# Attention start-up schedule: spacing of the early row-max, query and shift steps, two-head shift groups for the first batch, and a three-slot less_max buffer

A Trainium2 kernel in raw Bass, reviewed for correctness before it was run.

## The reference

~~~python
import numpy as np
import jax
import jax.numpy as jnp
def _softmax(x, axis=-1):
    return jax.nn.softmax(x, axis=axis)
def _gelu(x):
    return jax.nn.gelu(x, approximate=True)
def _silu(x):
    return jax.nn.silu(x)
def _sigmoid(x):
    return jax.nn.sigmoid(x)
def _layernorm(x, axis=-1, eps=1e-05):
    m = jnp.mean(x, axis=axis, keepdims=True)
    v = jnp.var(x, axis=axis, keepdims=True)
    return (x - m) / jnp.sqrt(v + eps)
def _scatter_add(tgt, idx, src, axis=0):
    return tgt.at[idx].add(src)
def _segment_sum(src, seg, n):
    return jax.ops.segment_sum(src, seg, n)
kernel_name = 'mk_seq_preln_d1_jaxref_r8_549cf1'
def setup_inputs(seed: int=0):
    np.random.seed(seed)
    _w = jnp.asarray
    def _L0_attn_setup():
        import jax, jax.numpy as jnp
        import numpy as np
        EPS = 1e-05
        HEADS = 16
        DIM_HEAD = 64
        SCALE = DIM_HEAD ** (-0.5)
        def _layernorm(x, g, b):
            mu = jnp.mean(x, axis=-1, keepdims=True)
            var = jnp.var(x, axis=-1, keepdims=True)
            return (x - mu) * jax.lax.rsqrt(var + EPS) * g + b
        key = jax.random.key(seed)
        ks = jax.random.split(key, 4)
        b, n, dim = (2, 256, 128)
        inner = HEADS * DIM_HEAD
        x = jax.random.normal(ks[0], (b, n, dim), dtype=jnp.float32)
        Wq = jax.random.normal(ks[1], (dim, inner), dtype=jnp.float32) * dim ** (-0.5)
        Wkv = jax.random.normal(ks[2], (dim, 2 * DIM_HEAD), dtype=jnp.float32) * dim ** (-0.5)
        Wo = jax.random.normal(ks[3], (inner, dim), dtype=jnp.float32) * inner ** (-0.5)
        return {'x': x, 'ln1_g': jnp.ones((dim,), jnp.float32), 'ln1_b': jnp.zeros((dim,), jnp.float32), 'Wq': Wq, 'Wkv': Wkv, 'Wo': Wo, 'ln2_g': jnp.ones((dim,), jnp.float32), 'ln2_b': jnp.zeros((dim,), jnp.float32)}
    _L0_attn_in = _L0_attn_setup()
    def _L0_ffn_setup():
        import jax, jax.numpy as jnp
        import numpy as np
        H = 128
        F = 512
        E = 8
        TOP_K = 2
        B, S = (1, 256)
        key = jax.random.key(seed)
        k0, k1, k2, k3 = jax.random.split(key, 4)
        hidden_states = jax.random.normal(k0, (B, S, H), dtype=jnp.float32)
        gate_w = jax.random.normal(k1, (E, H), dtype=jnp.float32) * 0.02
        gate_up_w = jax.random.normal(k2, (E, 2 * F, H), dtype=jnp.float32) * 0.02
        down_w = jax.random.normal(k3, (E, H, F), dtype=jnp.float32) * 0.02
        return {'hidden_states': hidden_states, 'gate_w': gate_w, 'gate_up_w': gate_up_w, 'down_w': down_w}
    _L0_ffn_in = _L0_ffn_setup()
    _d = {'L0_attn_x': _L0_attn_in['x'], 'L0_attn_ln1_g': _L0_attn_in['ln1_g'], 'L0_attn_ln1_b': _L0_attn_in['ln1_b'], 'L0_attn_Wq': _L0_attn_in['Wq'], 'L0_attn_Wkv': _L0_attn_in['Wkv'], 'L0_attn_Wo': _L0_attn_in['Wo'], 'L0_attn_ln2_g': _L0_attn_in['ln2_g'], 'L0_attn_ln2_b': _L0_attn_in['ln2_b'], 'L0_ffn_gate_w': _L0_ffn_in['gate_w'], 'L0_ffn_gate_up_w': _L0_ffn_in['gate_up_w'], 'L0_ffn_down_w': _L0_ffn_in['down_w']}
    _x0 = _d['L0_attn_x']
    _d['L0_attn_x'] = jax.random.normal(jax.random.fold_in(jax.random.key(seed), 1), (4, 512, 128), dtype=_x0.dtype)
    del _x0
    return _d
def reference(L0_attn_x, L0_attn_ln1_g, L0_attn_ln1_b, L0_attn_Wq, L0_attn_Wkv, L0_attn_Wo, L0_attn_ln2_g, L0_attn_ln2_b, L0_ffn_gate_w, L0_ffn_gate_up_w, L0_ffn_down_w):
    def _L0_attn_ref(x, ln1_g, ln1_b, Wq, Wkv, Wo, ln2_g, ln2_b):
        import jax, jax.numpy as jnp
        import numpy as np
        EPS = 1e-05
        HEADS = 16
        DIM_HEAD = 64
        SCALE = DIM_HEAD ** (-0.5)
        def _layernorm(x, g, b):
            mu = jnp.mean(x, axis=-1, keepdims=True)
            var = jnp.var(x, axis=-1, keepdims=True)
            return (x - mu) * jax.lax.rsqrt(var + EPS) * g + b
        b, n, dim = x.shape
        xn = _layernorm(x, ln1_g, ln1_b)
        q = xn @ Wq
        kv = xn @ Wkv
        k, v = jnp.split(kv, 2, axis=-1)
        q = q.reshape(b, n, HEADS, DIM_HEAD).transpose(0, 2, 1, 3) * SCALE
        sim = jnp.einsum('bhid,bjd->bhij', q, k)
        attn = jax.nn.softmax(sim.astype(jnp.float32), axis=-1).astype(x.dtype)
        out = jnp.einsum('bhij,bjd->bhid', attn, v)
        out = out.transpose(0, 2, 1, 3).reshape(b, n, HEADS * DIM_HEAD)
        return _layernorm(out @ Wo, ln2_g, ln2_b)
    def _L0_ffn_ref(hidden_states, gate_w, gate_up_w, down_w):
        import jax, jax.numpy as jnp
        import numpy as np
        H = 128
        F = 512
        E = 8
        TOP_K = 2
        B, S = (1, 256)
        b, s, h = hidden_states.shape
        x = hidden_states.reshape(-1, h)
        router_logits = x @ gate_w.T
        probs = jax.nn.softmax(router_logits.astype(jnp.float32), axis=-1)
        topw, sel = jax.lax.top_k(probs, TOP_K)
        topw = topw / jnp.sum(topw, axis=-1, keepdims=True)
        topw = topw.astype(x.dtype)
        combine = jnp.sum(jax.nn.one_hot(sel, E, dtype=x.dtype) * topw[..., None], axis=1)
        gu = jnp.einsum('th,efh->etf', x, gate_up_w)
        gate, up = (gu[..., :F], gu[..., F:])
        hact = up * jax.nn.gelu(gate, approximate=False)
        expert_out = jnp.einsum('etf,ehf->eth', hact, down_w)
        out = jnp.einsum('eth,te->th', expert_out, combine)
        return out.reshape(b, s, h)
    x = L0_attn_x
    x = x + _L0_attn_ref(_layernorm(x, axis=-1), L0_attn_ln1_g, L0_attn_ln1_b, L0_attn_Wq, L0_attn_Wkv, L0_attn_Wo, L0_attn_ln2_g, L0_attn_ln2_b)
    x = x + _L0_ffn_ref(_layernorm(x, axis=-1), L0_ffn_gate_w, L0_ffn_gate_up_w, L0_ffn_down_w)
    return x
_drawn_inputs = setup_inputs
def setup_inputs(seed=0):
    import zlib
    import numpy as np
    out = dict(_drawn_inputs(seed))
    spreads = {'L0_attn_ln1_g': (1.0, 0.2),
     'L0_attn_ln1_b': (0.0, 0.1),
     'L0_attn_ln2_g': (1.0, 0.2),
     'L0_attn_ln2_b': (0.0, 0.1)}
    factors = {'L0_ffn_gate_w': 8.0, 'L0_ffn_gate_up_w': 8.0, 'L0_ffn_down_w': 8.0}
    for name, (base, spread) in spreads.items():
        noise = np.random.default_rng([zlib.crc32(name.encode()), seed]).standard_normal(out[name].shape)
        drawn = base * np.exp(spread * noise) if base else spread * noise
        out[name] = jnp.asarray(drawn.astype(out[name].dtype))
    for name, factor in factors.items():
        out[name] = (out[name] * factor).astype(out[name].dtype)
    return out
~~~

## The kernel before

This version passed the check below.

Parts that the change does not touch are left out, as marked.

~~~python
from contextlib import ExitStack
import concourse.bass as bass
from concourse import mybir
F32 = mybir.dt.float32
F32R = mybir.dt.float32r
U32 = mybir.dt.uint32
ALU = mybir.AluOpType
ACT = mybir.ActivationFunctionType
AX_X = mybir.AxisListType.X
P = 128
HEADS = 16
DH = 64
EPS = 1e-5
UH = 8
UP = UH // 2
JT = 4
TOP_K = 2
Q_SLOTS = 10
SUM_SLOTS = 6
RAW_SLOTS = 5
SPREAD = 32
LOW_ROW = 32
def attention_schedule(units):
    slots, lead = UH * JT, MAX_LEAD
    placed = []
    def place(slot, order, kind, u, a):
        placed.append((slot, order, (kind, u, a)))
    for n, kind in enumerate(IN_STEPS):
        place(FIRST_V_AT if kind in ("V", "VC") else -1000 + n, 4, kind, 0, 0)
        for b in range(1, units // 2):
            place(2 * slots * (b - 1) + IN_AT[n] + (LATER if b == 1 else 0), 4, kind, b, 0)
    for b in range(units // 2 - 1):
        at, lag = (AFTER_AT, 2) if b < units // 2 - 2 else (LATE_AFTER_AT, 0.25)
        for n, kind in enumerate(AFTER_STEPS):
            place(2 * slots * (b + 1) + at[n], 4, kind, b, 0)
        for n in range(TOP_K * JT if b < units // 2 - 2 else EARLY_SENDS):
            place(2 * slots * (b + 1) + at[AFTER_STEPS.index("PLACE")] + lag * n, 4.5, "SEND", b, n)
    for pair in range(units * UP):
        u, p = divmod(pair, UP)
        at = (-30, -11, *FIRST_Q_AT)[pair] if pair < 4 else 8 * pair - 19 - lead
        place(at, 3, "Q", u, p)
        place(at + 1, 3, "QHI", u, p)
        place(-8 if pair == 1 else at + 1, 4, "QLO", u, p)
        for jt in range(JT):
            place(8 * pair + PV_AT[jt], 2, "PV", u, p * JT + jt)
        place(8 * pair + PV_AT[-1] + 1, 1, "RAW", u, p)
    for n in range(units * slots):
        u, a = divmod(n, slots)
        place(n, 0, "EXP", u, a)
        place(n - 15 if n < 12 else (n - 12) // 2 if n < 32 else n - 16 - lead, 1, "MAX", u, a)
    for n, (head, _) in enumerate(shifts(units)):
        place(FIRST_SHIFT_AT[n] if n < 2 else JT * head - lead + 1, 3, "SHIFT", n, 0)
    for u in range(units):
        after = slots * (u + 1)
        if u < units - 1:
            place(after + SUM_AT[0], 5, "SUM", u, 0)
            place(after + SUM_AT[1], 5, "SUM", u, 1)
            for n, kind in enumerate(RECIP_STEPS):
                place(after + RECIP_AT[n], 5, kind, u, 0)
            for c in range(UP):
                place(after + NORM_AT[c], 5, "NORM", u, c)
                place(after + NORM_AT[c] + OUT_LAG, 5, "OUT", u, c)
        else:
            for c, at in enumerate(LAST_SUM_AT):
                place(after + at, 6, "SUM", u, c)
            for n, (kind, a) in enumerate(LAST_STEPS):
                place(after + LAST_SUM_AT[1] + 1, 9 + n, kind, u, a)
    return [step for _, _, step in sorted(placed, key=lambda entry: entry[:2])]
MAX_LEAD = 6
IN_STEPS = ("STAT0", "APPLY0", "XT", "XL", "K", "KL", "V", "VC")
IN_AT = (5, 13, 17, 17, 21, 22, 25, 26)
AFTER_AT = (29, 30, 33, 45, 51, 52, 54, 54, 55, 57, 58, 60, 61, 63, 65, 67, 69, 84, 88, 92, 95)
LATE_AFTER_AT = (29, 30, 33, 40, 45, 47, 48, 48, 49, 50, 52, 53, 54, 54.5, 55, 55, 56, 58, 59, 60, 61)
PV_AT = (6, 8, 9, 11)
NORM_AT = (14, 17, 19, 22)
OUT_LAG = 5
RECIP_STEPS = ("SUMS", "SPREAD", "RECIP", "GATHER")
RECIP_AT = (6, 6, 9, 9)
SUM_AT = (-7, 5)
LAST_SUM_AT = (-7, 4)
LAST_STEPS = (("SUMS", 0), ("SPREAD", 0), ("RECIP", 0), ("GATHER", 0), ("NORM", 0), ("NORM", 1), ("OUT", 0),
              ("NORM", 2), ("OUT", 1), ("NORM", 3), ("OUT", 2), ("OUT", 3))
FIRST_Q_AT = (-3, 3)
FIRST_SHIFT_AT = (-7.5, 2)
FIRST_V_AT = 5
LATER = 8
VECTOR_HEADS = (7,)
WQ_PAIRS = (0, 1, 2, 4, 8)
BUSY = {"start": 20, "K": 8, "MAX": 5, "V": 3, "rows": 1}
def shifts(units):
    return [(0, 2), (2, 2)] + [(head, 4) for head in range(4, units * UH, 4)]
EXPERTS = 8
SLOT = P
ROW = P + 2
NOWHERE = 1 << 20
LIST_TILES = (9, 8)
FIRST_TILES = sum(LIST_TILES)
RAW_TILES = 6
EARLY_ROWS = 2
OPEN = 3
EARLY_SENDS = 0
AFTER_STEPS = ("YT", "YSTAT", "YADD", "XSTAT", "XNORM", "X3T", "LOGIT", "CHOOSE0", "CHOOSE1", "CHOOSE2",
               "CHOOSE3", "CHOOSE4", "CHOOSE5", "CHOOSE6", "CHOOSE7", "RANK", "PLACE", "LIST0", "LIST1", "LIST2", "LIST3")
def kernel_body(nc, x, ln1_g, ln1_b, wq, wkv, wo, ln2_g, ln2_b, gate_wT, gate_upT, downT,
                              eye, head_rows, sum_rows, low_parts, lower, out):
    NB, S, D = x.shape
    T = NB * S
    TPB = S // P
    E = gate_wT.shape[1]
    F = gate_upT.shape[2] // 2
    FC = F // P
    UNITS = NB * HEADS // UH
    PAIRS = HEADS // 2
    SCALE = float(DH) ** -0.5
    assert D == P and S == 4 * P and JT == TPB and UNITS == 2 * NB
    x_t = x.rearrange("b (p t) d -> b p t d", t=TPB)
    out_t = out.rearrange("b (p t) d -> b p t d", t=TPB)
    sorted_rows = nc.dram_tensor("sorted_rows", [(E + 1) * T, ROW], F32).ap()
    parts = nc.dram_tensor("parts", [TOP_K * T, P], F32).ap()
    NT = (TOP_K * T + E * (SLOT - 1)) // SLOT
    REST = NT - FIRST_TILES
    JS = T // SLOT
    for count, batches in ((LIST_TILES[0], NB - 2), (FIRST_TILES, NB - 1)):
        assert count * SLOT < TOP_K * batches * S - E * (SLOT - 1) + SLOT
    LB = NB - 1
    OLD_TILES = TOP_K * LB * S // SLOT + E - 1
    FILLS = (E + 1) * T // S
    steps = attention_schedule(UNITS)
    shift_heads = shifts(UNITS)
    first_heads = [head for head, _ in shift_heads]
    last_unit = UNITS - 1
    with ExitStack() as whole:
        def sb(stack, name, shape, dt=F32):
            return stack.enter_context(nc.sbuf_tensor(name, shape, dt))
        def ps(stack, name, shape):
            return stack.enter_context(nc.psum_tensor(name, shape, F32))
        def sem(name):
            return whole.enter_context(nc.semaphore(name))
# ... lines 139 to 208 left out
        y_ps = ps(whole, "y_ps", [P, S])
        assert (NB - 1) % 2 == 1 and E == EXPERTS and S % SLOT == 0
        half_set = sem("half_set")
        idle_set = sem("idle_set")
# ... lines 213 to 244 left out
        def tile_in(k):
            return k if k < FIRST_TILES else FIRST_TILES + (k - FIRST_TILES) // 2
        def tiles_with(k):
            return sum(tile_in(n) == tile_in(k) for n in range(NT))
        count = {"dve": 0, "pool": 0, "ln": 0, "ln_pool": 0, "ln_dve": 0}
        def link(dve, ins):
# ... lines 251 to 506 left out
        def list_tiles(dve, kind, n):
# ... lines 508 to 537 left out
            if kind == "LIST3":
                set_list(dve, first, count)
        def set_list(dve, first, count):
            link(dve, nc.vector.tensor_scalar(tile_j[:, 0:count], tile_j[:, 0:count], float(JS - 1), float(SLOT), ALU.min,
                                              ALU.mult))
# ... lines 543 to 546 left out
            nc.vector.tensor_copy(tile_at[:, 0, at], tile_e[:, 0:count])
            nc.vector.tensor_copy(tile_at[:, 1, at], tile_j[:, 0:count]).then_inc(tiles_ready, 1)
        def list_rest(dve, kind):
            links = [P, REST, 2 * E]
            if kind == "LIST0":
                link(dve, nc.vector.tensor_reduce(more[:, :], steps_more[:, :, :], AX_X, ALU.add))
                link(dve, nc.vector.tensor_reduce(starts[:, E:2 * E], steps_old[:, :, :], AX_X, ALU.add))
                link(dve, nc.vector.tensor_copy(starts[:, 0:E], begun[:, 0:E]))
                link(dve, nc.vector.memset(starts[:, 2 * E:2 * E + 1], 0.0))
                link(dve, nc.vector.tensor_tensor(lengths[:, 0:E], starts[:, E:2 * E], starts[:, 0:E], ALU.subtract))
                link(dve, nc.vector.tensor_tensor(lengths[:, E:2 * E], more[:, :], starts[:, E:2 * E], ALU.subtract))
                for n in range(2):
                    other = lengths[:, n * E:(n + 1) * E].unsqueeze(1).broadcast_to([P, E, E])
                    link(dve, nc.vector.tensor_tensor(cmp[:, n, :, :], other, tri[:, :, :], ALU.mult))
                    link(dve, nc.vector.tensor_reduce(ends[:, n * E:(n + 1) * E], cmp[:, n, :, :], AX_X, ALU.add))
                link(dve, nc.vector.tensor_tensor(ends[:, :], ends[:, :], lengths[:, :], ALU.add))
                link(dve, nc.vector.tensor_tensor(ends[:, E:2 * E], ends[:, E:2 * E],
                                                  ends[:, E - 1:E].broadcast_to([P, E]), ALU.add))
            if kind == "LIST1":
                link(dve, nc.vector.tensor_tensor(passed[:, :, :], ends[:, :].unsqueeze(1).broadcast_to(links),
                                                  places[:, :].unsqueeze(2).broadcast_to(links), ALU.is_le))
                link(dve, nc.vector.tensor_reduce(tile_e[:, :], passed[:, :, :], AX_X, ALU.add))
                link(dve, nc.vector.tensor_tensor(jumps[:, :], starts[:, 1:2 * E + 1], starts[:, 0:2 * E], ALU.subtract))
                link(dve, nc.vector.tensor_tensor(jumps[:, :], lengths[:, :], jumps[:, :], ALU.subtract))
                link(dve, nc.vector.tensor_scalar(second[:, :], tile_e[:, :], float(E) - 0.5, float(-E), ALU.is_gt, ALU.mult))
                link(dve, nc.vector.tensor_tensor(tile_e[:, :], tile_e[:, :], second[:, :], ALU.add))
            if kind == "LIST2":
                link(dve, nc.vector.tensor_tensor(passed[:, :, :], passed[:, :, :],
                                                  jumps[:, :].unsqueeze(1).broadcast_to(links), ALU.mult))
                link(dve, nc.vector.tensor_reduce(tile_j[:, :], passed[:, :, :], AX_X, ALU.add))
                link(dve, nc.vector.tensor_tensor(tile_j[:, :], places[:, :], tile_j[:, :], ALU.subtract))
                link(dve, nc.vector.tensor_tensor(tile_j[:, :], tile_j[:, :], starts[:, 0:1].broadcast_to([P, REST]),
# ... lines 579 to 586 left out
        def load_rows(sp, k, dst):
            at = sp.value_load(tile_at[0:1, 1, k:k + 1], min_val=0, max_val=(E + 1) * T - SLOT)
            sp.dma_start(dst, sorted_rows[bass.ds(at, SLOT), :]).then_inc(xs_in[tile_in(k)], 16)
        names = """wkv_in wq_in wo_in ones_set wkv_split wq_split headsel_set
            x_turned xnT_sb xh_ready xl_ready k_mm kh_ready kl_ready v_mm v_ready
            q_mm q_hi q_lo q_top max_mm max_done mrow_ready score_mm exp_done
            pv_mm raw_ready prob_folded head_sum sum_mm recip_done norm_mm ao_ready
            out_mm sums_copied spread_in rhl_in hs_in""".split()
        (wkv_in, wq_in, wo_in, ones_set, wkv_split, wq_split, headsel_set,
         x_turned, xnT_sb, xh_ready, xl_ready, k_mm, kh_ready, kl_ready, v_mm, v_ready,
         q_mm, q_hi, q_lo, q_top, max_mm, max_done, mrow_ready, score_mm, exp_done,
         pv_mm, raw_ready, prob_folded, head_sum, sum_mm, recip_done, norm_mm, ao_ready,
         out_mm, sums_copied, spread_in, rhl_in, hs_in) = [sem(n) for n in names]
        def vector_sums(head):
            return head // UH == last_unit and head % UH in VECTOR_HEADS
        gpsimd_heads = [h for h in range(UNITS * UH) if not vector_sums(h)]
        vector_heads = [h for h in range(UNITS * UH) if vector_sums(h)]
        vec_sum = sem("vec_sum")
        def sums_done(eng, heads):
# ... lines 606 to 625 left out
        def tail_sync(sp, kind, u):
# ... lines 627 to 633 left out
            if kind == "GATHER":
# ... lines 635 to 637 left out
                else:
                    sp.wait_ge(consts_set, 1)
                for part in range(2):
                    sp.dma_start(rhl[part * LOW_ROW:part * LOW_ROW + UH, :].bitcast(F32),
                                 halves[:, part, :].bitcast(F32)).then_inc(rhl_in, 16)
        def tail_scalar(act, kind, u, a):
            if kind == "SUMS":
# ... lines 645 to 648 left out
            if kind == "RAW":
# ... lines 650 to 653 left out
                nc.scalar.activation(raw[:, k % RAW_SLOTS, :], pv_ps[:, :], ACT.Copy).then_inc(raw_ready, 1)
            if kind == "OUT" and (u * UP + a) % PAIRS == PAIRS - 1:
                b = (u * UP + a) // PAIRS
                act.wait_ge(out_mm, PAIRS * (b + 1))
# ... lines 658 to 662 left out
        def tail_tensor(pe, kind, u, a):
            b = u // 2
            if kind == "SUM":
                k = 2 * u + a
                sums_done(pe, 4 * (k + 1))
                if a == 0 and u >= 1:
                    pe.wait_ge(ao_ready, u * UP)
                for i in range(4):
# ... lines 671 to 682 left out
            if kind == "OUT":
# ... lines 684 to 686 left out
                if k == 0:
                    pe.wait_ge(wo_in, 16)
                if c == 0 and b >= 1:
                    pe.wait_ge(y_ready, b)
                nc.tensor.matmul(y_ps[:, :], wof[:, c, :], ao[:, k % 2, :], start=c == 0,
                                 stop=c == PAIRS - 1).then_inc(out_mm, 1)
        last_pv = max(n for n, step in enumerate(steps) if step[0] == "PV")
        tail_steps = [step for step in steps[last_pv:] if step[0] in ("RAW", *RECIP_STEPS, "NORM", "OUT")]
        assert all(step in tail_steps or step[0] in ("PV", "SUM") for step in steps[last_pv:])
        steps = [step for step in steps if step not in tail_steps]
        with ExitStack() as att:
            q_hl = sb(att, "q_hl", [P, Q_SLOTS, S], F32R)
            q_hm = sb(att, "q_hm", [P, Q_SLOTS, S], F32R)
            xh = sb(att, "xh", [P, 2, S], F32R)
            xl = sb(att, "xl", [P, 2, S], F32R)
            wqh = sb(att, "wqh", [P, HEADS * DH], F32R)
            wql = sb(att, "wql", [P, HEADS * DH], F32R)
            gcol = sb(att, "gcol", [P, 1])
            bcol = sb(att, "bcol", [P, 1])
            xn = x3
            xnT = z[:, :, :].rearrange("p t d -> p (t d)")
            khh = sb(att, "khh", [P, 2, S], F32R)
            kly = sb(att, "kly", [P, 2, S], F32R)
            v = sb(att, "v", [P, 2, TPB, DH])
            wkh = sb(att, "wkh", [P, P], F32R)
            wkl = sb(att, "wkl", [P, P], F32R)
            wvh = sb(att, "wvh", [P, DH], F32R)
            wvl = sb(att, "wvl", [P, DH], F32R)
            less_max = sb(att, "less_max", [P, 2, 32], F32R)
            mrow = sb(att, "mrow", [32, 2, P], F32R)
            prob = sb(att, "prob", [P, 4, JT, S])
            fold = sb(att, "fold", [P, 2, S])
            blank = raw_w[:, 0:TPB * ROW].rearrange("p (t c) -> p t c", c=ROW)
            idle_rows = q_hm[:, Q_SLOTS - 1, :]
            wq_raw = prob[:, 0, 0:2, :].rearrange("p a s -> p (a s)")
            wk_raw = prob[:, 1, 0, 0:P]
            wv_raw = prob[:, 1, 0, P:P + DH]
            hs_raw = raw[:, RAW_SLOTS - 1, :].rearrange("p (u n) -> p u n", n=P)
            max_ps = ps(att, "max_ps", [P, 2, S])
            s_ps = ps(att, "s_ps", [P, 2, S])
            blank_set = sem("blank_set")
            mrow_in = [sem(f"mrow_in{n}") for n in range(2)]
            def rows_came(eng, n):
                eng.wait_ge(mrow_in[n % 2], 16 * sum(heads // 2 for _, heads in shift_heads[n % 2:n + 1:2]))
            def k_bank(b):
                return pv_ps if b == 0 else q_ps
            block = att.enter_context(nc.Block())
            @block.sync
            def _(sp):
                sp.dma_start(x1[:, 0:TPB, :], x_t[0]).then_inc(x1_in[0], 16)
# ... lines 737 to 743 left out
                sp.dma_start(wq_raw, wq).then_inc(wq_in, 16)
                sp.dma_start(wof[:, :, :], wo.rearrange("(c p) n -> p c n", p=P)).then_inc(wo_in, 16)
                for half in range(2):
                    for part in range(2):
                        row = part * LOW_ROW + half * UH // 2
                        sp.dma_start(hs_raw[row:row + UH // 2, :, :],
                                     head_rows[half + 2 * part:P:32, :, :]).then_inc(hs_in, 16)
                for b in range(1, NB):
                    sp.dma_start(x1[:, b * TPB:(b + 1) * TPB, :], x_t[b]).then_inc(x1_in[b], 16)
                for dst, src in ((g2[:, :], ln2_g.partition_broadcast(P)), (b2[:, :], ln2_b.partition_broadcast(P)),
                                 (gw[:, :], gate_wT), (tri[:, :, :], lower)):
                    sp.dma_start(dst, src).then_inc(consts2_in, 16)
                for kind, u, a in steps:
                    tail_sync(sp, kind, u)
                    if kind == "SHIFT":
                        head, heads = shift_heads[u]
                        sp.wait_ge(mrow_ready, u + 1)
                        if head >= Q_SLOTS:
                            sp.wait_ge(score_mm, (head + heads - Q_SLOTS) * JT)
                        for h in range(0, heads, 2):
                            slot = (head + h) % Q_SLOTS
                            first = (head % 4 + h) * JT
                            sp.dma_start(q_hm[DH:DH + 1, slot:slot + 2, :].bitcast(F32),
                                         mrow[first:first + 2 * JT, u % 2, :].bitcast(F32)).then_inc(mrow_in[u % 2], 16)
                        if u == 0:
                            sp.wait_ge(blank_set, 1)
                        for n in range(4 * u, min(4 * u + 4, FILLS)):
                            sp.dma_start(sorted_rows[n * S:(n + 1) * S, :].rearrange("(p r) c -> p r c", r=TPB),
                                         blank[:, :, :]).then_inc(rows_filled, 16)
                    if kind == "V" and u == NB - 1:
                        sp.wait_ge(rows_filled, 16 * FILLS)
                        for e in range(E):
                            load_gate_up(sp, e)
                sp.wait_ge(tiles_ready, 1)
                sp.wait_ge(rows_sent, 16 * TOP_K * TPB * (LB - 1))
                for k in range(EARLY_ROWS):
                    load_rows(sp, k, xs_early[:, k, :])
            @block.gpsimd
            def _(pool):
                nc.gpsimd.memset(idle_rows.bitcast(F32), 0.0).then_inc(idle_set, 1)
                nc.gpsimd.memset(minus_half[:, :], -0.5).then_inc(half_set, 1)
                pool.wait_ge(half_set, 1)
                def split(raw_ap, high, low, done):
# ... lines 787 to 803 left out
                for kind, u, a in steps:
                    if kind == "STAT0":
                        ln_rsqrt(pool, twice=True)
                    if kind == "STAT0" and u == 0:
                        pool.wait_ge(wkv_in, 48)
                        split(wk_raw, wkh[:, :], wkl[:, :], wkv_split)
                        split(wv_raw, wvh[:, :], wvl[:, :], wkv_split)
                        pool.wait_ge(wq_in, 16)
                        for first, end in zip(WQ_PAIRS, WQ_PAIRS[1:]):
                            part = slice(first * P, end * P)
                            split(wq_raw[:, part], wqh[:, part], wql[:, part], wq_split)
                    if kind == "Q":
                        k = u * UP + a
# ... lines 817 to 820 left out
                        if k == 0:
                            link_pool(pool, nc.gpsimd.memset(headsel[:, :, :].bitcast(F32), 0.0))
                            link_pool(pool, nc.gpsimd.memset(rhl[:, :].bitcast(F32), 0.0))
                            pool.wait_ge(hs_in, 64)
                            for part in range(2):
                                held = slice(part * LOW_ROW, part * LOW_ROW + UH)
                                nc.gpsimd.tensor_scalar(headsel[held, :, :], hs_raw[held, :, :], 1.0, 1.0, ALU.mult,
                                                        ALU.mult).then_inc(headsel_set, 1)
                                pool.wait_ge(headsel_set, part + 1)
                            set_constants(pool)
                    if kind == "EXP" and a % JT == JT - 1:
                        head = u * UH + a // JT
                        if not vector_sums(head):
                            done = gpsimd_heads.index(head)
# ... lines 835 to 842 left out
                            nc.gpsimd.tensor_tensor(psums[:, head % SUM_SLOTS, :], fold[:, 0, :], fold[:, 1, :],
                                                    ALU.add).then_inc(head_sum, 1)
                    if kind == "XL" and u >= 1:
                        pool.wait_ge(xh_ready, u + 1)
                        nc.gpsimd.tensor_tensor(xl[:, u % 2, :], xnT[:, :], xh[:, u % 2, :].bitcast(F32),
                                                ALU.subtract).then_inc(xl_ready, 1)
                    if (kind, u) == ("YT", 0) or (kind == "VC" and u >= 1):
                        add_offset(pool, u)
                    if kind in AFTER_STEPS:
# ... lines 852 to 855 left out
            def _(dve):
                nc.vector.memset(kly[DH:DH + 1, :, :].bitcast(F32), 1.0).then_inc(ones_set, 1)
                link(dve, nc.vector.memset(less_max[:, :, :].bitcast(F32), 0.0))
                for kind, u, a in steps:
                    b = u
# ... lines 861 to 869 left out
                    if kind == "XT":
# ... lines 871 to 876 left out
                        nc.vector.tensor_scalar(xnT[:, :], q_ps[:, :], gcol[:, :], bcol[:, :], ALU.mult,
                                                ALU.add).then_inc(xnT_sb, 1)
                    if kind == "XL" and b == 0:
                        dve.wait_ge(xh_ready, 1)
                        nc.vector.tensor_tensor(xl[:, 0, :], xnT[:, :], xh[:, 0, :].bitcast(F32),
                                                ALU.subtract).then_inc(xl_ready, 1)
                    if kind == "KL":
                        dve.wait_ge(kh_ready, b + 1)
                        nc.vector.tensor_tensor(kly[0:DH, b % 2, :], k_bank(b)[0:DH, :],
                                                khh[0:DH, b % 2, :].bitcast(F32),
                                                ALU.subtract).then_inc(kl_ready, 1)
                    if kind == "QLO":
                        for hd in range(2):
                            h = 2 * (u * UP + a) + hd
                            dve.wait_ge(q_hi, h + 1)
                            nc.vector.tensor_tensor(q_hl[DH:P, h % Q_SLOTS, :], q_ps[DH * hd:DH * hd + DH, :],
                                                    q_hl[0:DH, h % Q_SLOTS, :].bitcast(F32),
                                                    ALU.subtract).then_inc(q_lo, 1)
                    if kind == "MAX":
                        k = u * UH * JT + a
                        head, it = divmod(k, JT)
                        group, i = divmod(head, 4)
                        dve.wait_ge(max_mm, k + 1)
                        col = i * JT + it
                        if i == 0 and it == 0 and group >= 2:
                            dve.wait_ge(mrow_ready, group)
                        if head == 2 and it == 0:
                            dve.wait_ge(mrow_ready, 1)
                        nc.vector.tensor_reduce(less_max[:, group % 2, col:col + 1], max_ps[:, k % 2, :], AX_X,
                                                ALU.max, negate=True).then_inc(max_done, 1)
                    if kind == "SHIFT":
                        head, heads = shift_heads[u]
                        group = head // 4
                        dve.wait_ge(max_done, (head + heads) * JT)
                        if u >= 2:
                            rows_came(dve, u - 2)
                        for n in range(P // 32):
                            part = slice(32 * n, 32 * n + 32)
                            last = nc.vector.transpose(mrow[:, u % 2, part].bitcast(F32),
                                                       less_max[part, group % 2, :].bitcast(F32))
                        last.then_inc(mrow_ready, 1)
                    if kind == "EXP" and a % JT >= 1 and vector_sums(u * UH + a // JT):
                        head, jt = u * UH + a // JT, a % JT
                        total = psums[:, head % SUM_SLOTS, :]
                        if jt == 1:
                            dve.wait_ge(sum_mm, (head - SUM_SLOTS) // 4 + 1)
                        dve.wait_ge(exp_done, head * JT + jt + 1)
                        added = nc.vector.tensor_tensor(total, prob[:, head % 4, 0, :] if jt == 1 else total,
                                                        prob[:, head % 4, jt, :], ALU.add)
                        if jt < JT - 1:
                            link(dve, added)
                        else:
                            added.then_inc(vec_sum, 1)
                    tail_vector(dve, kind, u, a)
                    if kind in AFTER_STEPS:
                        after_vector(dve, kind, b, q_ps)
            @block.scalar
            def _(act):
                for kind, u, a in steps:
                    b = u
                    if kind == "APPLY0":
# ... lines 938 to 961 left out
                    if kind == "EXP":
                        k = u * UH * JT + a
                        head, jt = divmod(k, JT)
                        act.wait_ge(score_mm, k + 1)
                        if k == 0:
                            act.wait_ge(wkv_split, 2)
                            act.wait_ge(wq_split, len(WQ_PAIRS) - 1)
                            act.wait_ge(headsel_set, 2)
                        elif head >= 4 and jt == 0:
                            act.wait_ge(pv_mm, (head - 4) // 2 + 1)
                            if vector_sums(head - 4):
# ... lines 973 to 981 left out
            def _(pe):
                def product(dst, wh, wl, mh, ml, start, stop):
                    nc.tensor.matmul(dst, wh, mh, start=start, stop=False, skip_group_check=True)
                    nc.tensor.matmul(dst, wl, mh, start=False, stop=False, skip_group_check=True)
                    return nc.tensor.matmul(dst, wh, ml, start=False, stop=stop, skip_group_check=True)
                def bank_read(kind, u, a):
                    if kind in AFTER_STEPS:
                        return after_bank_read(kind, u)
                    return {"XT": (xnT_sb, u + 1), "K": (kl_ready, u + 1), "V": (v_ready, u + 1),
                            "Q": (q_lo, 2 * (u * UP + a + 1))}[kind]
                def keep_busy(times):
# ... lines 993 to 998 left out
                for kind, u, a in steps:
                    b = u // 2
                    if u == 0 and a == 0 and kind in BUSY:
                        keep_busy(BUSY[kind])
                    if kind in ("XT", "K", "V", "Q", "YT", "X3T", "LOGIT", "RANK") and (kind, u) != ("K", 0):
                        if in_bank:
                            pe.wait_ge(*bank_read(*in_bank))
# ... lines 1006 to 1016 left out
                                True, True).then_inc(k_mm, 1)
                    if kind == "V":
                        for t in range(TPB):
                            tile = slice(t * P, (t + 1) * P)
                            last = product(q_ps[:, t * DH:(t + 1) * DH], xh[:, u % 2, tile], xl[:, u % 2, tile],
                                           wvh[:, :], wvl[:, :], t == 0, t == TPB - 1)
                        last.then_inc(v_mm, 1)
                    if kind == "Q":
                        c = (u * UP + a) % PAIRS
                        if u * UP + a in WQ_PAIRS[:-1]:
                            pe.wait_ge(wq_split, WQ_PAIRS.index(c) + 1)
                        if u == 0 and a == 0:
                            pe.wait_ge(xl_ready, 1)
                        wcols = slice(c * P, (c + 1) * P)
                        product(q_ps[:, :], wqh[:, wcols], wql[:, wcols], xh[:, b % 2, :], xl[:, b % 2, :],
                                True, True).then_inc(q_mm, 1)
                    if kind == "MAX":
                        i, it = divmod(a, JT)
                        k = u * UH * JT + a
                        if it == 0:
                            pe.wait_ge(q_lo, u * UH + i + 1)
                        if 2 <= k < 12:
                            keep_busy(BUSY["rows"])
                        if k >= 2:
                            pe.wait_ge(max_done, k - 1)
                        nc.tensor.matmul(max_ps[:, k % 2, :], q_hl[:, k // JT % Q_SLOTS, it * P:(it + 1) * P],
                                         khh[:, b % 2, :], start=True, stop=True).then_inc(max_mm, 1)
                    if kind == "EXP":
                        k = u * UH * JT + a
                        i, jt = divmod(a, JT)
                        if k == 0:
                            pe.wait_ge(ones_set, 1)
                        if a == 0 and u % 2 == 0:
                            pe.wait_ge(kl_ready, b + 1)
                        if jt == 0 and k // JT in first_heads:
                            n = first_heads.index(k // JT)
                            rows_came(pe, n)
                        if a % (2 * JT) == 0:
                            pe.wait_ge(q_top, u * UP + i // 2 + 1)
                        if k >= 2:
                            pe.wait_ge(exp_done, k - 1)
                        keys = slice(jt * P, (jt + 1) * P)
                        slot = k // JT % Q_SLOTS
# ... lines 1060 to 1064 left out
                    if kind == "PV":
                        pair, jt = divmod(a, JT)
                        k = u * UP + pair
                        pe.wait_ge(exp_done, k * 2 * JT + JT + jt + 1)
                        if a == 0:
                            pe.wait_ge(v_ready, b + 1)
                        if jt == 0 and k >= 1:
                            pe.wait_ge(raw_ready, k)
                        for hd in range(2):
# ... lines 1074 to 1086 left out
        with ExitStack() as moe:
            GU, DN = 2 * F, FC * P
# ... lines 1089 to 1091 left out
            EOW = 16
# ... lines 1093 to 1107 left out
            TWO_BANKS = 14
            def down_ps(k):
                return (y_ps if k >= TWO_BANKS and k % 2 else sum_ps)[:, 0:P]
            bank = y_ps
            def rows(k):
                if k < EARLY_ROWS:
                    return xs_early[:, k, :]
                return xs_first[:, k - EARLY_ROWS, :] if k < FIRST_TILES else xs_rest[:, k - FIRST_TILES, :]
            names = """wh_ready wd_in xt_mm xeh_ready xel_ready gate_mm up_mm gelu_done ha_ready ht_mm ht_ready
                eow_ready out_ready out_sent wl_ready wl_pool""".split()
# ... lines 1118 to 1121 left out
            BETWEEN = {"YT": 3, "YSTAT": 3, "YADD": 4, "XSTAT": 4, "XNORM": 5, "X3T": 6, "LOGIT": 6, "CHOOSE0": 6, "CHOOSE1": 7,
# ... lines 1123 to 1125 left out
            SEND_AT = 9
            ROW_SENDS = range(SEND_AT, SEND_AT + TOP_K * TPB * 2 // 3 + 1)
            assert SEND_AT >= BETWEEN["PLACE"] and EOW >= TOP_K * TPB + 4
            BEHIND = ("LOGIT",)
            def between(k):
                return [kind for kind in AFTER_STEPS if BETWEEN[kind] == k]
            def results_due(k):
                due = 0
                for turn in range(3, k + 1):
# ... lines 1135 to 1139 left out
                    due = min(due + step, turn - 2, NT)
                return due
            VECTOR_LOW = 3
            def low_gate_up(eng, e, done):
# ... lines 1144 to 1164 left out
            def _(sp):
# ... lines 1166 to 1176 left out
                for n, batches in ((1, NB - 1), (2, NB)):
                    first = sum(LIST_TILES[:n])
                    sp.wait_ge(tiles_ready, n + 1)
                    sp.wait_ge(rows_sent, 16 * TOP_K * TPB * batches)
                    for k in range(first, first + LIST_TILES[n] if n == 1 else NT):
                        load_rows(sp, k, rows(k))
                for k in range(OLD_TILES - EOW, OLD_TILES):
# ... lines 1184 to 1322 left out
            def _(pe):
                def turn_in(k):
# ... lines 1325 to 1331 left out
                    nc.tensor.transpose(xt_ps[:, :], rows(k)[:, 0:P], ident[:, :]).then_inc(xt_mm, 1)
                def weights(k, of_each, first, width):
                    return bass.ds(tile_expert[k] * of_each + first, width)
                def times(dst, k, first):
                    cols = weights(k, GU, first, F)
                    if k < RAW_TILES:
# ... lines 1338 to 1443 left out
def kernel(**inputs):
# ... lines 1445 to 1461 left out
    for name, a in data.items():
        arrays[f"in_{name}"] = a
        args.append(nc.dram_tensor(f"in_{name}", a.shape, _mybir.dt.from_np(a.dtype), kind="ExternalInput").ap())
    out = nc.dram_tensor("out_0", data["x"].shape, F32, kind="ExternalOutput").ap()
# ... lines 1466 to 1469 left out
~~~

## The change

The change smooths the start of attention. Row-max steps for the first batch are spread at 0.78 of a slot each, and query projections 2 and 3 move a little later, so that exponentials are not held up behind a burst of vector work. Heads 4 to 15 now send their negated maxima in groups of two heads rather than four, as heads 0 to 3 already did, so each group's row can leave as soon as its own maxima are done. `less_max` becomes a ring of three slots indexed by shift number, so that row-max work can run ahead of the transposes.

~~~diff
--- before.py
+++ after.py
@@ -39,16 +39,16 @@
         u, p = divmod(pair, UP)
         at = (-30, -11, *FIRST_Q_AT)[pair] if pair < 4 else 8 * pair - 19 - lead
         place(at, 3, "Q", u, p)
         place(at + 1, 3, "QHI", u, p)
-        place(-8 if pair == 1 else at + 1, 4, "QLO", u, p)
+        place(-7.4 if pair == 1 else at + 1, 4, "QLO", u, p)
         for jt in range(JT):
             place(8 * pair + PV_AT[jt], 2, "PV", u, p * JT + jt)
         place(8 * pair + PV_AT[-1] + 1, 1, "RAW", u, p)
     for n in range(units * slots):
         u, a = divmod(n, slots)
         place(n, 0, "EXP", u, a)
-        place(n - 15 if n < 12 else (n - 12) // 2 if n < 32 else n - 16 - lead, 1, "MAX", u, a)
+        place(n - 15 if n < 10 else 0.78 * (n - 10) if n < 64 else n - 16 - lead, 1, "MAX", u, a)
     for n, (head, _) in enumerate(shifts(units)):
         place(FIRST_SHIFT_AT[n] if n < 2 else JT * head - lead + 1, 3, "SHIFT", n, 0)
     for u in range(units):
         after = slots * (u + 1)
@@ -79,17 +79,18 @@
 SUM_AT = (-7, 5)
 LAST_SUM_AT = (-7, 4)
 LAST_STEPS = (("SUMS", 0), ("SPREAD", 0), ("RECIP", 0), ("GATHER", 0), ("NORM", 0), ("NORM", 1), ("OUT", 0),
               ("NORM", 2), ("OUT", 1), ("NORM", 3), ("OUT", 2), ("OUT", 3))
-FIRST_Q_AT = (-3, 3)
-FIRST_SHIFT_AT = (-7.5, 2)
+FIRST_Q_AT = (0, 5)
+FIRST_SHIFT_AT = (-7.5, 4.5)
 FIRST_V_AT = 5
 LATER = 8
 VECTOR_HEADS = (7,)
+MAX_SLOTS = 3
 WQ_PAIRS = (0, 1, 2, 4, 8)
 BUSY = {"start": 20, "K": 8, "MAX": 5, "V": 3, "rows": 1}
 def shifts(units):
-    return [(0, 2), (2, 2)] + [(head, 4) for head in range(4, units * UH, 4)]
+    return [(head, 2) for head in range(0, 16, 2)] + [(head, 4) for head in range(16, units * UH, 4)]
 EXPERTS = 8
 SLOT = P
 ROW = P + 2
 NOWHERE = 1 << 20
@@ -711,9 +712,9 @@
             wkh = sb(att, "wkh", [P, P], F32R)
             wkl = sb(att, "wkl", [P, P], F32R)
             wvh = sb(att, "wvh", [P, DH], F32R)
             wvl = sb(att, "wvl", [P, DH], F32R)
-            less_max = sb(att, "less_max", [P, 2, 32], F32R)
+            less_max = sb(att, "less_max", [P, MAX_SLOTS, 32], F32R)
             mrow = sb(att, "mrow", [32, 2, P], F32R)
             prob = sb(att, "prob", [P, 4, JT, S])
             fold = sb(att, "fold", [P, 2, S])
             blank = raw_w[:, 0:TPB * ROW].rearrange("p (t c) -> p t c", c=ROW)
@@ -761,9 +762,9 @@
                         if head >= Q_SLOTS:
                             sp.wait_ge(score_mm, (head + heads - Q_SLOTS) * JT)
                         for h in range(0, heads, 2):
                             slot = (head + h) % Q_SLOTS
-                            first = (head % 4 + h) * JT
+                            first = h * JT
                             sp.dma_start(q_hm[DH:DH + 1, slot:slot + 2, :].bitcast(F32),
                                          mrow[first:first + 2 * JT, u % 2, :].bitcast(F32)).then_inc(mrow_in[u % 2], 16)
                         if u == 0:
                             sp.wait_ge(blank_set, 1)
@@ -894,27 +895,24 @@
                                                     ALU.subtract).then_inc(q_lo, 1)
                     if kind == "MAX":
                         k = u * UH * JT + a
                         head, it = divmod(k, JT)
-                        group, i = divmod(head, 4)
+                        n = max(n for n, (first, _) in enumerate(shift_heads) if first <= head)
                         dve.wait_ge(max_mm, k + 1)
-                        col = i * JT + it
-                        if i == 0 and it == 0 and group >= 2:
-                            dve.wait_ge(mrow_ready, group)
-                        if head == 2 and it == 0:
-                            dve.wait_ge(mrow_ready, 1)
-                        nc.vector.tensor_reduce(less_max[:, group % 2, col:col + 1], max_ps[:, k % 2, :], AX_X,
+                        col = k - shift_heads[n][0] * JT
+                        if col == 0 and n >= MAX_SLOTS:
+                            dve.wait_ge(mrow_ready, n - MAX_SLOTS + 1)
+                        nc.vector.tensor_reduce(less_max[:, n % MAX_SLOTS, col:col + 1], max_ps[:, k % 2, :], AX_X,
                                                 ALU.max, negate=True).then_inc(max_done, 1)
                     if kind == "SHIFT":
                         head, heads = shift_heads[u]
-                        group = head // 4
                         dve.wait_ge(max_done, (head + heads) * JT)
                         if u >= 2:
                             rows_came(dve, u - 2)
                         for n in range(P // 32):
                             part = slice(32 * n, 32 * n + 32)
                             last = nc.vector.transpose(mrow[:, u % 2, part].bitcast(F32),
-                                                       less_max[part, group % 2, :].bitcast(F32))
+                                                       less_max[part, u % MAX_SLOTS, :].bitcast(F32))
                         last.then_inc(mrow_ready, 1)
                     if kind == "EXP" and a % JT >= 1 and vector_sums(u * UH + a // JT):
                         head, jt = u * UH + a // JT, a % JT
                         total = psums[:, head % SUM_SLOTS, :]
@@ -1034,9 +1032,9 @@
                         i, it = divmod(a, JT)
                         k = u * UH * JT + a
                         if it == 0:
                             pe.wait_ge(q_lo, u * UH + i + 1)
-                        if 2 <= k < 12:
+                        if 2 <= k < 10:
                             keep_busy(BUSY["rows"])
                         if k >= 2:
                             pe.wait_ge(max_done, k - 1)
                         nc.tensor.matmul(max_ps[:, k % 2, :], q_hl[:, k // JT % Q_SLOTS, it * P:(it + 1) * P],
~~~

## The check

The check is the build for the chip, then a run in the instruction-level simulator with its race detector on. The run must end, and the outputs must be finite and agree with the reference within bounds. The ways it can end:

A. it passes
B. a data race: two accesses to the same memory (SBUF, PSUM or DRAM) that nothing orders, a PSUM bank conflict among them
C. a semaphore race: a wait that different increments can meet, or an increment or clear that is not ordered with a wait and can change what the wait sees
D. deadlock or hang: instructions wait on each other for ever, whether the build finds the cycle, the simulator stops, or the run times out
E. NaN or inf turns up in an output or on the way
F. wrong values: finite, but they differ from the reference by more than the check allows
G. a read of memory that was never written or still holds another tile's data, or an access out of bounds
H. the build refuses the kernel: no space, an operand or instruction that the hardware rules do not allow, or a check of the builder such as low-precision accumulation
I. the chip stops the program with an error

## The review, before the run

Every engine walks one sorted list of steps, so a moved slot number changes the program order of all engines at once. Order matters most where a PSUM bank is shared.

**less_max ring.** DVE both writes it (MAX) and reads it (the SHIFT transposes). Reuse is guarded by `dve.wait_ge(mrow_ready, n - MAX_SLOTS + 1)`, so shift n-3 must come earlier in DVE order.
- n=3 starts at MAX 24 (slot 10.92); shift 0 is at -7.5.
- n=4 starts at 17.16; shift 1 is at 4.5.
- n=5 starts at 23.4; shift 2 is at 11.
- n=8 starts at 42; shift 5 is at 35.
- n=9 starts at 58; shift 6 is at 43.

All are safe. Columns 8 to 31 are zeroed by the memset, and for two-head groups they land in mrow rows that are not sent.

**SHIFT against MAX.** Shift 0 needs 8 maxima (the last at -8). Shift 1 needs 16 (MAX 15 at 3.9, shift at 4.5). Shift 2 needs 24 (10.14 against 11), shift 7 needs 64 (41.34 against 51) and shift 8 needs 80 (57 against 59). Safe.

**mrow and q_hm row 64.** `first = h * JT` matches the new columns. `rows_came` sums `heads // 2` per parity, which equals the DMAs issued. Head 10 waits for `score_mm` 8. The 36 fills need nine shifts and there are twenty. Safe.

**q_lo before MAX.** MAX 8 (-7) follows QLO 1 (-7.4). MAX 16 (4.68) follows QLO 2 (1), MAX 24 (10.92) follows QLO 3 (6) and MAX 32 (17.16) follows QLO 4 (8). Safe.

**q_hl reuse and idle_rows.** QHI 5 at slot 16 overwrites heads 0 and 1, whose MAX steps ended at -8; later pairs have similar room. Slot 9 is first written after Q 4 at slot 7, behind the last visible `keep_busy`, at V. Safe.

**q_ps, the place that deserves the least trust.** XT, V and Q all write it. Before each new use PE runs `pe.wait_ge(*bank_read(*in_bank))`, and for a Q that means `(q_lo, 2 * (u * UP + a + 1))`. Previously Q 3 was at slot 3 and QLO 3 at 4, both ahead of V at `FIRST_V_AT = 5`.

With `FIRST_Q_AT = (0, 5)`, Q 3 sits at (5, order 3), V(0) and VC(0) at (5, order 4), QHI 3 at (6, 3) and QLO 3 at (6, 4). MAX 17 is at 0.78 * 7 = 5.46. The relevant orders are:
- PE: Q 3, V(0), MAX 17. V(0) finds `in_bank` = Q 3 and waits for `q_lo` >= 8.
- DVE: MAX 16 (4.68), MAX 17 (5.46), QLO 3 (6). MAX 17 waits for `max_mm` >= 18.

`q_lo` reaches 8 only at QLO 3, behind MAX 17 on DVE. `max_mm` reaches 18 only at PE's MAX 17, behind V(0) on PE. That is a closed cycle and no other increment can break it: `q_lo` stands at 6 after QLO 2.

A second cycle probably exists. VC must read PSUM, so it runs on ACT or DVE (the Trainium skill's PSUM page says GpSimd and DMA cannot reach PSUM). It waits for V while standing ahead of QHI 3 and QLO 3. Its code is not shown, but the first cycle does not depend on it.

Only batch 0 is affected. For batch 1, V is at 33, after QLO 7 at 32.

**Other.** Fractional slots are only sort keys. `less_max` grows by 128 bytes per partition, so a space failure is unlikely. The numerics are unchanged. No unordered access was found before slot 5.

Chances: A 2%, B 1%, C 1%, D 93%, E 0.5%, F 1%, G 0.5%, H 1%, I 0%.

Forecast: D

## The result

The version deadlocked.

~~~text
DeadlockException: Deadlock detected!
simulate(): machine quiescent with 59 timeline(s) still parked — deadlock:
  core 0 I-1008: parked on SemWait { wait: SyncWait { sync_type: semaphore, id: 191, ant_name: Some("max_mm"), wait_mode: sem_ge_imm, wait_value: Some(18), wait_reg: None }, receive_overhead_ns: 7 }
  core 0 I-1010: parked on DeviceAcquire { device: Engine { engine: DVE, component: WAIT_STAGE }, role: OTHER, parts: DeviceParts { mask: 65535, mode: 0 } }
  core 0 I-1012: parked on DeviceAcquire { device: Engine { engine: DVE, component: WAIT_STAGE }, role: OTHER, parts: DeviceParts { mask: 65535, mode: 0 } }
  core 0 I-1014: parked on DeviceAcquire { device: Engine { engine: DVE, component: WAIT_STAGE }, role: OTHER, parts: DeviceParts { mask: 65535, mode: 0 } }
  core 0 I-1016: parked on DeviceAcquire { device: Engine { engine: DVE, component: WAIT_STAGE }, role: OTHER, parts: DeviceParts { mask: 65535, mode: 0 } }
  core 0 I-1018: parked on DeviceAcquire { device: Engine { engine: DVE, component: WAIT_STAGE }, role: OTHER, parts: DeviceParts { mask: 65535, mode: 0 } }
  core 0 I-1020: parked on DeviceAcquire { device: Engine { engine: DVE, component: WAIT_STAGE }, role: OTHER, parts: DeviceParts { mask: 65535, mode: 0 } }
  core 0 I-1022: parked on DeviceAcquire { device: Engine { engine: DVE, component: WAIT_STAGE }, role: OTHER, parts: DeviceParts { mask: 65535, mode: 0 } }
  core 0 I-1024: parked on DeviceAcquire { device: Engine { engine: DVE, component: WAIT_STAGE }, role: OTHER, parts: DeviceParts { mask: 65535, mode: 0 } }
  core 0 I-2275: parked on SemWait { wait: SyncWait { sync_type: semaphore, id: 185, ant_name: Some("v_mm"), wait_mode: sem_ge_imm, wait_value: Some(1), wait_reg: None }, receive_overhead_ns: 8 }
  core 0 I-2277: parked on DeviceAcquire { device: Engine { engine: Activation, component: WAIT_STAGE }, role: OTHER, parts: DeviceParts { mask: 65535, mode: 0 } }
  core 0 I-2279: parked on DeviceAcquire { device: Engine { engine: Activation, component: WAIT_STAGE }, role: OTHER, parts: DeviceParts { mask: 65535, mode: 0 } }
  core 0 I-2280: parked on DeviceAcquire { device: Engine { engine: Activation, component: WAIT_STAGE }, role: OTHER, parts: DeviceParts { mask: 65535, mode: 0 } }
  core 0 I-2282: parked on DeviceAcquire { device: Engine { engine: Activation, component: WAIT_STAGE }, role: OTHER, parts: DeviceParts { mask: 65535, mode: 0 } }
  core 0 I-2284: parked on DeviceAcquire { device: Engine { engine: Activation, component: WAIT_STAGE }, role
~~~

## The repair

A later version passed the same check. Against the failing version:

~~~diff
--- before.py
+++ after.py
@@ -74,19 +74,19 @@
 PV_AT = (6, 8, 9, 11)
 NORM_AT = (14, 17, 19, 22)
 OUT_LAG = 5
 RECIP_STEPS = ("SUMS", "SPREAD", "RECIP", "GATHER")
 RECIP_AT = (6, 6, 9, 9)
 SUM_AT = (-7, 5)
 LAST_SUM_AT = (-7, 4)
 LAST_STEPS = (("SUMS", 0), ("SPREAD", 0), ("RECIP", 0), ("GATHER", 0), ("NORM", 0), ("NORM", 1), ("OUT", 0),
               ("NORM", 2), ("OUT", 1), ("NORM", 3), ("OUT", 2), ("OUT", 3))
-FIRST_Q_AT = (0, 5)
+FIRST_Q_AT = (0, 4)
 FIRST_SHIFT_AT = (-7.5, 4.5)
 FIRST_V_AT = 5
 LATER = 8
 VECTOR_HEADS = (7,)
 MAX_SLOTS = 3
 WQ_PAIRS = (0, 1, 2, 4, 8)
 BUSY = {"start": 20, "K": 8, "MAX": 5, "V": 3, "rows": 1}
 def shifts(units):
     return [(head, 2) for head in range(0, 16, 2)] + [(head, 4) for head in range(16, units * UH, 4)]
~~~

## Why

**The fault.** The change sets `FIRST_Q_AT = (0, 5)`. Pair 3 takes the second number, so with `place(at, 3, "Q", u, p)` its steps sort as follows:
- Q 3 at (5, 3).
- QHI 3 at (6, 3).
- QLO 3 at (6, 4).

`FIRST_V_AT = 5` puts V(0) and VC(0) at (5, 4), between Q 3 and its QHI. Before the change Q 3 stood at 3 and QLO 3 at 4, so both came before V.

V and Q share `q_ps`. Before reusing the bank, PE runs `pe.wait_ge(*bank_read(*in_bank))`. At V(0) the bank holds Q 3, so the wait is `q_lo` >= 2 * (3 + 1) = 8. QLO 0 to 2 give 6; only QLO 3 on DVE gives the last two.

The new MAX formula puts MAX 17 at 0.78 * 7 = 5.46. The orders in code are:
- PE: Q 3 (5), V(0) (5), MAX 17 (5.46).
- DVE: MAX 16 (4.68), MAX 17 (5.46), QLO 3 (6).

PE is held at V(0) until QLO 3 runs. DVE reaches MAX 17 first and waits for `max_mm` >= 17 + 1 = 18, which only PE's MAX 17, behind V(0), can supply. The first parked line that the tool prints is that wait: `max_mm` with `wait_value: Some(18)`. The DVE instructions behind it are parked on DVE's `WAIT_STAGE`.

The tool also prints a wait on `v_mm` for 1, followed by instructions parked on the Activation engine. That fits VC(0) on ACT, waiting for V(0); the VC code is in lines left out. If QHI 3 also runs on ACT, it stands behind VC, and QLO 3 needs its `q_hi`: a second cycle through V. If QHI runs on DVE instead, it is behind MAX 17. Either way V(0) can never start.

**The repair.** One number changes: `FIRST_Q_AT = (0, 4)`.
- Q 3 moves to (4, 3).
- QHI 3 moves to (5, 3), ahead of VC at (5, 4).
- QLO 3 moves to (5, 4), ahead of MAX 17 at 5.46.

On PE, Q 3 precedes V and waits only for `q_lo` 6, from QLO 2 at slot 1. Every increment that V(0) waits for now lies behind nothing that needs V. Both cycles are removed and no wait is weakened, so this is a cure.

The margin is small. A value of 4.5 would put QLO 3 at 5.5, after MAX 17, and close the first cycle again (not run). V(0) and QLO 3 now share the key (5, 4), which is harmless because they run on PE and DVE.

**Lines with no part in it.** The `MAX_SLOTS` ring, the two-head `shifts`, `first = h * JT`, the QLO 1 move to -7.4 and the `keep_busy` bound all stay in the passing version. The 0.78 spacing also stays. It chooses which MAX step is caught, but it is not at fault alone. With `(0, 5)` the old formula would put MAX 24 at (6, 1), still ahead of QLO 3 on DVE (not run).

**Not settled.** The printed text is cut off before any PE line, so PE's stop at `q_lo` 8 is derived from the code. Which engine runs QHI is in lines left out.

## On a chip

The chip would hang as well. The semaphore waits are real ones in the code, the Trainium skill's TensorE page makes ACT and DVE strict FIFO and lets PE pull forward only weight loads, and its page on debugging hangs lists an unsatisfiable set of semaphore waits as a cause. No run on a chip is shown.

## The review in hindsight

The review was right in letter and in cause. The deciding step was to treat the shared bank as a wait with a number: "V(0) finds `in_bank` = Q 3 and waits for `q_lo` >= 8". It then listed PE and DVE in sorted order and saw that MAX 17 at 5.46 precedes QLO 3 at 6. Its prediction, "MAX 17 waits for `max_mm` >= 18", is the first parked line that the tool prints.

It offered the cycle through VC only as probable, with the engine left open between ACT and DVE. The tool's `v_mm` wait, followed by parked Activation instructions, fits ACT. That caution was sound, because the VC code is left out and the first cycle does not need it.

Its safe findings on the `less_max` ring, the shift rows and the `q_lo` order before MAX agree with the repair, which passes: it leaves the ring and shift lines unchanged and moves only pair 3's Q, QHI and QLO one slot earlier.

## What to carry to other kernels

When steps are moved in a schedule that every engine walks, list the new order for each engine around every shared PSUM bank. Check that no step that empties the bank stands, on its own engine, behind a step that needs the bank's next user or work queued behind that user on its engine. Fractional positions count as order: compare the actual sort keys, ties included. Check the count that the bank's wait asks for against the increments that can happen before it.
